# A change to a kernel

A Trainium2 kernel in Tile for eight cores. Each change is traced through the code before it is run; then its result is given, and at the end why.

## The inputs

From the reference program:

~~~python
kernel_name = 'mk_flamingo_gated_d1_seqx_r4_5b9086'
~~~

The reference program's inputs, by name, type and shape, before any split over the cores:

~~~text
x: bfloat16 [4, 512, 256]
ctx_1024: bfloat16 [4, 512, 256]
g_xattn: bfloat16 [1]
g_ffn: bfloat16 [1]
L0_xattn_Wq: bfloat16 [256, 256]
L0_xattn_bq: bfloat16 [256]
L0_xattn_Wk: bfloat16 [256, 256]
L0_xattn_bk: bfloat16 [256]
L0_xattn_Wv: bfloat16 [256, 256]
L0_xattn_bv: bfloat16 [256]
L0_xattn_Wo: bfloat16 [256, 256]
L0_xattn_bo: bfloat16 [256]
L0_ffn_q_node_w: bfloat16 [15, 256]
L0_ffn_q_node_b: bfloat16 [15]
L0_ffn_q_w1: bfloat16 [16, 256, 64]
L0_ffn_q_b1: bfloat16 [16, 64]
L0_ffn_q_w2: bfloat16 [16, 64, 256]
L0_ffn_q_b2: bfloat16 [16, 256]
L0_ffn_k_node_w: bfloat16 [15, 256]
L0_ffn_k_node_b: bfloat16 [15]
L0_ffn_k_w1: bfloat16 [16, 256, 64]
L0_ffn_k_b1: bfloat16 [16, 64]
L0_ffn_k_w2: bfloat16 [16, 64, 256]
L0_ffn_k_b2: bfloat16 [16, 256]
L0_ffn_v_node_w: bfloat16 [15, 256]
L0_ffn_v_node_b: bfloat16 [15]
L0_ffn_v_w1: bfloat16 [16, 256, 64]
L0_ffn_v_b1: bfloat16 [16, 64]
L0_ffn_v_w2: bfloat16 [16, 64, 256]
L0_ffn_v_b2: bfloat16 [16, 256]
~~~

## The kernel

This version passes the check below.

~~~python
from contextlib import ExitStack
import ml_dtypes
import numpy as np
import concourse.bass as bass
from concourse import mybir
from concourse.kernels.custom_comms.operand import DstId, get_peer_info, remote_transfer
from concourse.libnrt import PhysicalAddress, logical_to_physical_core_id
F32 = mybir.dt.float32
F16 = mybir.dt.float16
BF = mybir.dt.bfloat16
ACT = mybir.ActivationFunctionType
ALU = mybir.AluOpType
AX = mybir.AxisListType
BIG = 2.0**100
SHIFT = -16 * float(np.log(2.0))
NODE_POS = {"k": 0, "v": 32, "q": 64}
def input_shard_spec():
    b = ("core_a", "core_b")
    return {"x": (b, None, None), "ctx_1024": (b, None, None)}
def _tree_matrix():
    rows = np.zeros((16, 16), np.float32)
    for leaf in range(16):
        node = leaf + 15
        rights = 0
        while node > 0:
            parent = (node - 1) // 2
            right = node == 2 * parent + 2
            rows[parent, leaf] = 1.0 if right else -1.0
            rights += int(right)
            node = parent
        rows[15, leaf] = -rights
    return rows
def kernel(tc, ins, outs):
    nc = tc.nc
    out = outs[0]
    PE, V, S, G, SP = nc.tensor, nc.vector, nc.scalar, nc.gpsimd, nc.sync
    tree = _tree_matrix()
    bf = ml_dtypes.bfloat16
    def u16(m):
        return np.ascontiguousarray(m).view(np.uint16).reshape(128, -1)
    rm = np.zeros((128, 2), np.float32)
    for h in range(8):
        rm[16 * h : 16 * h + 16, h % 2] = 1.0
    c1 = np.concatenate([u16(np.eye(128).astype(bf)), u16(np.eye(128, dtype=np.float16)), u16(rm)], axis=1)
    c_1 = nc.inline_tensor(c1.view(bf), name="c_1")
    pl = np.zeros((128, 96), np.float16)
    nb = np.zeros((128, 2), bf)
    pm = np.zeros((96, 1024), bf)
    for n in NODE_POS.values():
        pl[n : n + 16, n : n + 16] = tree
        pl[n + 15, n + 16] = 1.0
        nb[n + 15] = 1.0
        pm[n : n + 16] = np.repeat(np.eye(16), 64, axis=1) * -BIG
    c2 = np.zeros((2, 128, 418), np.uint16)
    for p in range(2):
        mt = (np.arange(128)[:, None] <= 2 * np.arange(64)[None, :] + p).astype(bf)
        c2[p] = np.concatenate([u16(mt), u16(pl), u16(nb), u16(np.eye(128, dtype=np.float32))], axis=1)
    c_2 = nc.inline_tensor(c2.view(bf), name="c_2")
    c_pm = nc.inline_tensor(pm, name="c_pm")
    mk = np.zeros((2, 128, 256), np.float32)
    for p in range(2):
        mk[p] = np.where(np.arange(256)[None, :] <= 2 * np.arange(128)[:, None] + p, 0.0, -1e30)
    c_mask = nc.inline_tensor(mk, name="c_mask")
    par = nc.sync.snap(nc.sync.partition_id() % 2)
    para = nc.scalar.snap(nc.scalar.partition_id() % 2)
    with (
        tc.sbuf_pool(name="w", bufs=1) as W,
        tc.sbuf_pool(name="wk", bufs=2) as WK,
        tc.psum_pool(name="ps", bufs=3) as PS,
        tc.psum_pool(name="po", bufs=1) as PO,
    ):
        idle = W.tile([128, 512], BF, name="idle")
        V.memset(idle[:], 0.0)
        kvpeer = W.tile([128, 2, 2, 256], F16, name="kvpeer")
        every = W.tile([128, 2, 8, 256], BF, name="every")
        def sb(shape, dt, name, src=None):
            t = W.tile(shape, dt, name=name)
            if src is not None:
                SP.dma_start(out=t[:], in_=src)
            return t
        wraw = {}
        def loadw(n):
            wraw[n] = sb([128, 2, 256], BF, n + "_raw", ins["L0_xattn_" + n].rearrange("(t p) d -> p t d", p=128))
        cs1 = sb([128, 260], BF, "cs1", c_1[:, :])
        idbf = cs1[:, 0:128]
        id16 = cs1[:, 128:256].bitcast(F16)
        rowm = cs1[:, 256:260].bitcast(F32)
        x_sb = sb([128, 2, 256], BF, "x_sb")
        xv = ins["x"].rearrange("b (t q two) d -> two b q t d", t=2, two=2)
        S.dma_start(out=x_sb[:], in_=xv[bass.ds(para, 1), 0])
        bcb = W.tile([128, 4], BF, name="bcb")
        S.dma_start(out=bcb[:, 0:2], in_=ins["L0_xattn_bq"].rearrange("(t p) -> p t", p=128))
        S.dma_start(out=bcb[:, 2:4], in_=ins["L0_xattn_bk"].rearrange("(t p) -> p t", p=128))
        loadw("Wq")
        loadw("Wk")
        ctx_sb = sb([128, 4, 256], BF, "ctx_sb", ins["ctx_1024"][0].rearrange("(t p) d -> p t d", p=128))
        loadw("Wv")
        warm = W.tile([128, 2], F32, name="warm")
        V.memset(warm[:], 0.0)
        S.activation(warm[:, 0:1], warm[:, 1:2], ACT.Exp)
        bvb = sb([128, 256], BF, "bvb", ins["L0_xattn_bv"][:].unsqueeze(0).to_broadcast([128, 256]))
        gg = W.tile([128, 2], BF, name="gg")
        SP.dma_start(out=gg[:, 0:1], in_=ins["g_xattn"][:].unsqueeze(0).to_broadcast([128, 1]))
        SP.dma_start(out=gg[:, 1:2], in_=ins["g_ffn"][:].unsqueeze(0).to_broadcast([128, 1]))
        bob = sb([128, 256], BF, "bob", ins["L0_xattn_bo"][:].unsqueeze(0).to_broadcast([128, 256]))
        cs2 = sb([128, 418], BF, "cs2")
        SP.dma_start(out=cs2[:], in_=c_2[bass.ds(par, 1)][0])
        maskT = cs2[:, 0:64]
        pleaf = cs2[0:96, 64:160].bitcast(F16)
        nbc = cs2[0:96, 160:161]
        id32 = cs2[:, 162:418].bitcast(F32)
        V.memset(every[:], 0.0)
        loadw("Wo")
        nw_raw = W.tile([96, 256], BF, name="nw_raw")
        V.memset(nw_raw[:], 0.0)
        for n, o in NODE_POS.items():
            SP.dma_start(out=nbc[o : o + 15, :], in_=ins[f"L0_ffn_{n}_node_b"][:].unsqueeze(1))
            SP.dma_start(out=nw_raw[o : o + 15, :], in_=ins[f"L0_ffn_{n}_node_w"][:, :])
        pm_s = sb([96, 1024], BF, "pm_s", c_pm[:, :])
        b2_s = W.tile([96, 3, 256], BF, name="b2_s")
        V.memset(b2_s[:], 0.0)
        w1, w2, w1raw = {}, {}, {}
        for i, (n, o) in enumerate(NODE_POS.items()):
            w1r = sb([128, 16, 128], BF, "w1r" + n, ins[f"L0_ffn_{n}_w1"].rearrange("l (p e) h -> p l (e h)", e=2))
            w1[n] = W.tile([128, 2, 16, 64], BF, name="w1" + n)
            w1raw[n] = w1r
            SP.dma_start(out=pm_s[o + 16 : o + 17, :], in_=ins[f"L0_ffn_{n}_b1"].rearrange("l h -> (l h)").unsqueeze(0))
            SP.dma_start(out=b2_s[o : o + 16, i, :], in_=ins[f"L0_ffn_{n}_b2"][:, :])
            w2[n] = sb([128, 8, 256], BF, "w2" + n, ins[f"L0_ffn_{n}_w2"].rearrange("(m l) h o -> (l h) m o", l=2))
        phalf = W.tile([128, 2], F32, name="phalf")
        G.memset(phalf[:], -0.5)
        shift = W.tile([128, 1], F32, name="shift")
        G.memset(shift[:], SHIFT)
        PT = [W.tile([128, 2 * t + 2, 16, 128], BF, name=f"PT{t}") for t in range(2)]
        for t in range(2):
            G.memset(PT[t][:, 2 * t + 1, :, 0:64], 0.0)
        V16 = W.tile([128, 4, 16, 17], F16, name="V16")
        G.memset(V16[:, :, :, 16:17], 1.0)
        nsel = W.tile([96, 2, 3, 128], F16, name="nsel")
        G.memset(nsel[:], 0.0)
        def ps(dt=F32, n=512):
            return PS.tile([128, n], dt, tag="m", name="m")
        def fill(n, w=256):
            p = ps()
            for _ in range(n):
                PE.matmul(p[:, 0:w], lhsT=idle[:, 0:128], rhs=idle[:, 0:w], start=True, stop=True)
        wT = {}
        def transw(n, copy):
            p = ps(BF, 1024)
            for dc in range(2):
                for oc in range(2):
                    PE.transpose(p[:, dc * 256 + oc * 128 : dc * 256 + (oc + 1) * 128], wraw[n][:, oc, dc * 128 : (dc + 1) * 128], idbf[:])
            wT[n] = W.tile([128, 2, 256], BF, name=n + "_T")
            copy(wT[n][:], p[:, 0:512].rearrange("p (a b) -> p a b", a=2))
        def layernorm(src, dst, t):
            st = WK.tile([128, 6], F32, name="st")
            ag = WK.tile([128, 2], F32, name="ag")
            rs = WK.tile([128, 1], F32, name="rs")
            V.bn_stats(st[:], src[:, t, :])
            V.bn_aggr(ag[:], st[:])
            V.tensor_scalar(rs[:], ag[:, 1:2], 1e-5, None, op0=ALU.add)
            G.tensor_tensor(rs[:], rs[:], phalf[:, 0:1], op=ALU.pow)
            V.tensor_scalar(dst[:, t, :], src[:, t, :], ag[:, 0:1], rs[:, 0:1], op0=ALU.subtract, op1=ALU.mult)
        xn = W.tile([128, 2, 256], F16, name="xn")
        xst = W.tile([128, 2, 6], F32, name="xst")
        xag = W.tile([128, 2, 2], F32, name="xag")
        xrs = W.tile([128, 2], F32, name="xrs")
        bcol = W.tile([128, 4], F32, name="bcol")
        bqm = W.tile([128, 2, 2], F32, name="bqm")
        xnT = W.tile([128, 2, 256], F16, name="xnT")
        Q32 = W.tile([128, 2, 2, 256], F16, name="Q32")
        ctxT = W.tile([128, 2, 512], BF, name="ctxT")
        KT = W.tile([128, 2, 512], F16, name="KT")
        tg = W.tile([128, 2], F32, name="tg")
        xb = W.tile([128, 2, 256], F32, name="xb")
        tgbo = W.tile([128, 256], F32, name="tgbo")
        nbn = W.tile([96, 1], F32, name="nbn")
        def arrange(n, half):
            ls = slice(8 * half, 8 * half + 8)
            G.tensor_copy(w1[n][:, :, ls], w1raw[n][:, ls].rearrange("p l (e h) -> p e l h", e=2))
        def x_norm():
            for t in range(2):
                V.bn_stats(xst[:, t], x_sb[:, t, :])
                V.bn_aggr(xag[:, t], xst[:, t])
            V.tensor_scalar(xrs[:], xag[:, :, 1], 1e-5, None, op0=ALU.add)
            G.tensor_tensor(xrs[:], xrs[:], phalf[:], op=ALU.pow)
        def x_apply(t):
            V.tensor_scalar(xn[:, t, :], x_sb[:, t, :], xag[:, t, 0:1], xrs[:, t : t + 1], op0=ALU.subtract, op1=ALU.mult)
        def ctx_transpose():
            for dc in range(2):
                p = ps(BF, 1024)
                for t in range(4):
                    PE.transpose(p[:, t * 128 : (t + 1) * 128], ctx_sb[:, t, dc * 128 : (dc + 1) * 128], idbf[:])
                (V.tensor_copy if dc else S.copy)(ctxT[:, dc], p[:, 0:512])
        def keys(half, gs):
            hs = slice(half * 256, half * 256 + 256)
            for g in gs:
                p = ps()
                for dc in range(2):
                    PE.matmul(p[:, 0:256], lhsT=wT["Wk"][:, dc, g * 128 : (g + 1) * 128], rhs=ctxT[:, dc, hs], start=dc == 0, stop=dc == 1)
                if half:
                    V.tensor_scalar(KT[:, g, hs], p[:, 0:256], bcol[:, 2 + g : 3 + g], None, op0=ALU.add)
                else:
                    S.activation(KT[:, g, hs], p[:, 0:256], ACT.Identity, bias=bcol[:, 2 + g : 3 + g])
        def qtrans(t):
            ts = slice(t * 128, (t + 1) * 128)
            p = ps(F16, 1024)
            for dc in range(2):
                PE.transpose(p[:, dc * 128 : (dc + 1) * 128], xn[:, t, dc * 128 : (dc + 1) * 128], id16[:])
            V.tensor_copy(xnT[:, :, ts], p[:, 0:256].rearrange("p (a b) -> p a b", a=2))
        def queries(t, g):
            ts = slice(t * 128, (t + 1) * 128)
            p = ps()
            for dc in range(2):
                PE.matmul(p[:, 0:128], lhsT=wT["Wq"][:, dc, g * 128 : (g + 1) * 128], rhs=xnT[:, dc, ts], start=dc == 0, stop=dc == 1)
            if t == 0:
                V.tensor_scalar(Q32[:, g, 0, ts], p[:, 0:128], bcol[:, g : g + 1], rowm[:, 0:1], op0=ALU.add, op1=ALU.mult)
                S.activation(Q32[:, g, 1, ts], p[:, 0:128], ACT.Identity, bias=bqm[:, 1, g : g + 1], scale=rowm[:, 1:2])
            else:
                q = WK.tile([128, 128], F16, name="q16")
                V.tensor_scalar(q[:], p[:, 0:128], bcol[:, g : g + 1], None, op0=ALU.add)
                for hh in range(2):
                    G.tensor_scalar(Q32[:, g, hh, ts], q[:], rowm[:, hh : hh + 1], None, op0=ALU.mult)
        def vals(kbs):
            for kb in kbs:
                p = ps()
                for dc in range(2):
                    PE.matmul(p[:, 0:256], lhsT=ctxT[:, dc, kb * 128 : (kb + 1) * 128], rhs=wT["Wv"][:, dc, :], start=dc == 0, stop=dc == 1)
                V.tensor_tensor(V16[:, kb, :, 0:16], p[:, 0:256].rearrange("p (h d) -> p h d", h=16), bvb[:].rearrange("p (h d) -> p h d", h=16), op=ALU.add)
        idx = {"k": 0, "v": 1, "q": 2}
        O16 = W.tile([128, 2, 256], F16, name="O16")
        x1 = W.tile([128, 2, 256], F32, name="x1")
        z = W.tile([128, 2, 256], F32, name="z")
        zh = W.tile([128, 2, 2, 128], F16, name="zh")
        zl = W.tile([128, 2, 2, 128], F16, name="zl")
        sel = W.tile([96, 2, 128], F16, name="sel")
        nwT = W.tile([128, 2, 96], BF, name="nwT")
        def node_weights():
            p = ps(BF, 1024)
            nwv = nw_raw.rearrange("n (p e) -> n e p", e=2)
            for e in range(2):
                PE.transpose(p[:, e * 96 : (e + 1) * 96], nwv[:, e, :], idbf[0:96, 0:96])
            V.tensor_copy(nwT[:], p[:, 0:192].rearrange("p (a b) -> p a b", a=2))
        def heads(j):
            r, g, hh = j // 4, j // 2 % 2, j % 2
            return 8 * g + 2 * r + hh
        def scores(t, ST, order, aa):
            for kb in order:
                q0 = 128 * t if kb < 2 * t + 1 else 128 * t + 64
                w = 128 * (t + 1) - q0
                for a in aa:
                    s = ST.tile([128, 1024], F32, tag="st", name="st")
                    for g in range(2):
                        for i in range(2):
                            r = 2 * a + i
                            rs = slice(32 * r, 32 * r + 32)
                            c0 = i * 512 + g * 2 * w
                            PE.matmul(s[:, c0 : c0 + 2 * w], lhsT=KT[rs, g, kb * 128 : (kb + 1) * 128], rhs=Q32[rs, g, :, q0 : q0 + w], start=True, stop=True)
                    dst = PT[t][:, kb, 8 * a : 8 * a + 8, 128 - w : 128]
                    src = s.rearrange("p (i x) -> p i x", i=2)[:, :, 0 : 4 * w].rearrange("p i (h q) -> p i h q", h=4)
                    S.activation(dst.rearrange("p (i h) q -> p i h q", i=2), src, ACT.Exp, bias=shift[:, 0:1], scale=0.25)
                    yield
                    if kb >= 2 * t:
                        dd = PT[t][:, kb, 8 * a : 8 * a + 8, (kb - 2 * t) * 64 : (kb - 2 * t) * 64 + 64]
                        V.tensor_tensor(dd, dd, maskT[:].unsqueeze(1).to_broadcast([128, 8, 64]), op=ALU.mult)
                    yield
        rcs = W.tile([128, 2, 16], F32, name="rcs")
        def normalize(t, o):
            V.reciprocal(rcs[:, t], o[:, :, 16])
            V.tensor_tensor(O16[:, t, :].rearrange("p (h d) -> p h d", h=16), o[:, :, 0:16], rcs[:, t].unsqueeze(2).to_broadcast([128, 16, 16]), op=ALU.mult)
        flag = W.tile([1, 1], mybir.dt.int32, name="flag")
        def guard():
            ge = WK.tile([128, 32], F32, name="ge")
            rv = rcs.rearrange("p t h -> p (t h)")
            V.tensor_scalar(ge[:], rv, 2.0**-110, None, op0=ALU.is_ge)
            V.scalar_tensor_tensor(ge[:], rv, 2.0**100, ge[:], op0=ALU.is_le, op1=ALU.mult)
            ok = WK.tile([128, 2], F32, name="ok")
            G.memset(ok[:, 1:2], 1.0)
            V.tensor_reduce(ok[:, 0:1], ge[:], axis=AX.X, op=ALU.min)
            yield
            p = ps()
            PE.matmul(p[0:1, 0:1], lhsT=ok[:, 0:1], rhs=ok[:, 1:2], start=True, stop=True)
            V.tensor_copy(flag[:], p[0:1, 0:1])
            yield
        def attend_with_max():
            mask = W.tile([128, 256], F32, name="mask")
            SP.dma_start(out=mask[:], in_=c_mask[bass.ds(par, 1)][0])
            quad = W.tile([128, 4], F32, name="quad")
            V.memset(quad[:], 0.0)
            for r in range(4):
                V.memset(quad[32 * r : 32 * r + 32, r : r + 1], 1.0)
            with tc.For_i(0, 16) as h:
                g, r, hh = h // 8, h % 8 // 2, h % 2
                qh = WK.tile([128, 256], F16, name="qh")
                qv = Q32.rearrange("p g h q -> p (g h) q")
                V.tensor_copy(qh[:], qv[:, bass.ds(g * 2 + hh, 1)].rearrange("p o q -> p (o q)"))
                m = WK.tile([128, 1], F32, name="mh")
                V.tensor_copy(m[:], quad[:, bass.ds(r, 1)])
                V.tensor_scalar(qh[:], qh[:], m[:, 0:1], None, op0=ALU.mult)
                kh = WK.tile([128, 512], F16, name="kh")
                V.tensor_copy(kh[:], KT[:, bass.ds(g, 1)].rearrange("p o k -> p (o k)"))
                vh = WK.tile([128, 4, 17], F16, name="vh")
                V.tensor_copy(vh[:], V16[:, :, bass.ds(h, 1)].rearrange("p k o d -> p k (o d)"))
                for t in range(2):
                    nk = 256 * (t + 1)
                    p = ps()
                    PE.matmul(p[:, 0:nk], lhsT=qh[:, t * 128 : (t + 1) * 128], rhs=kh[:, 0:nk], start=True, stop=True)
                    s = WK.tile([128, 512], F32, name="s")
                    if t:
                        V.tensor_copy(s[:, 0:256], p[:, 0:256])
                    V.tensor_tensor(s[:, nk - 256 : nk], p[:, nk - 256 : nk], mask[:], op=ALU.add)
                    mx = WK.tile([128, 1], F32, name="mx")
                    V.tensor_reduce(mx[:], s[:, 0:nk], axis=AX.X, op=ALU.max, negate=True)
                    nmx = WK.tile([128, 1], F32, name="nmx")
                    V.tensor_scalar(nmx[:], mx[:], 0.25, None, op0=ALU.mult)
                    P = WK.tile([128, 512], F16, name="P")
                    S.activation(P[:, 0:nk], s[:, 0:nk], ACT.Exp, bias=nmx[:, 0:1], scale=0.25)
                    pt = ps(F16, 1024)
                    for kb in range(nk // 128):
                        PE.transpose(pt[:, kb * 128 : (kb + 1) * 128], P[:, kb * 128 : (kb + 1) * 128], id16[:])
                    Pt = WK.tile([128, 512], F16, name="Pt")
                    S.copy(Pt[:, 0:nk], pt[:, 0:nk])
                    o = PO.tile([128, 16, 17], F32, tag="o", name="o")
                    for kb in range(nk // 128):
                        PE.matmul(o[:, 0, :], lhsT=Pt[:, kb * 128 : (kb + 1) * 128], rhs=vh[:, kb, :], start=kb == 0, stop=kb == nk // 128 - 1)
                    rc = WK.tile([128, 1], F32, name="rc")
                    V.reciprocal(rc[:], o[:, 0, 16:17])
                    V.tensor_scalar(O16[:, t, bass.ds(h * 16, 16)], o[:, 0, 0:16], rc[:, 0:1], None, op0=ALU.mult)
        def values(t, order):
            o = PO.tile([128, 16, 17], F32, tag="o", name="o")
            for n, kb in enumerate(order):
                for j in range(16):
                    PE.matmul(o[:, heads(j), :], lhsT=PT[t][:, kb, j, :], rhs=V16[:, kb, heads(j), :], start=n == 0 and j == 0, stop=n == len(order) - 1 and j == 15, skip_group_check=True)
                    if j % 8 == 7:
                        yield
            normalize(t, o)
            yield
        def project(t):
            yield 3
            OT = WK.tile([128, 2, 128], F16, name="OT")
            p = ps(F16, 1024)
            for dc in range(2):
                PE.transpose(p[:, dc * 128 : (dc + 1) * 128], O16[:, t, dc * 128 : (dc + 1) * 128], id16[:])
            V.tensor_copy(OT[:], p[:, 0:256].rearrange("p (a b) -> p a b", a=2))
            yield 2
            p = ps()
            for dc in range(2):
                PE.matmul(p[:, 0:256], lhsT=OT[:, dc, :], rhs=wT["Wo"][:, dc, :], start=dc == 0, stop=dc == 1)
            V.scalar_tensor_tensor(x1[:, t, :], p[:, 0:256], tg[:, 0:1], xb[:, t, :], op0=ALU.mult, op1=ALU.add)
            layernorm(x1, z, t)
            yield 9
            zv = z[:, t, :].rearrange("n (p e) -> n e p", e=2)
            p = ps()
            for e in range(2):
                PE.transpose(p[:, e * 128 : (e + 1) * 128], zv[:, e, :], id32[:])
            pz = p[:, 0:256].rearrange("p (a b) -> p a b", a=2)
            V.tensor_copy(zh[:, t], pz)
            V.tensor_tensor(zl[:, t], pz, zh[:, t], op=ALU.subtract)
            yield 3
            p = ps()
            for e in range(2):
                PE.matmul(p[0:96, 0:128], lhsT=nwT[:, e, :], rhs=zh[:, t, e, :], start=e == 0, stop=False)
            yield 2
            for e in range(2):
                PE.matmul(p[0:96, 0:128], lhsT=nwT[:, e, :], rhs=zl[:, t, e, :], start=False, stop=e == 1)
            bits = WK.tile([96, 128], F16, name="bits")
            V.tensor_scalar(bits[:], p[0:96, 0:128], nbn[:, 0:1], None, op0=ALU.is_ge)
            yield 2
            p = ps()
            PE.matmul(p[0:96, 0:128], lhsT=pleaf[:], rhs=bits[:], start=True, stop=True)
            for n, o in NODE_POS.items():
                V.tensor_scalar(nsel[o : o + 32, t, idx[n], :], p[o : o + 32, 0:128], 0.0, None, op0=ALU.not_equal)
            V.tensor_scalar(sel[:, t, :], p[0:96, 0:128], 0.0, None, op0=ALU.is_equal)
        KV2 = [W.tile([128, 2, 256], F16, name=f"KV2_{t}") for t in range(2)]
        Q2 = W.tile([128, 2, 2, 128], F16, name="Q2")
        evac = [0]
        def relu(dst, src):
            evac[0] += 1
            if evac[0] % 2:
                V.tensor_scalar(dst, src, 0.0, None, op0=ALU.max)
            else:
                S.activation(dst, src, ACT.Relu)
        hpool = []
        def hidden(n, t, hT):
            for half in range(2):
                p = hpool[0].tile([128, 512], F32, tag="h", name="h")
                for mm in range(4):
                    m = 4 * half + mm
                    sl = p[:, mm * 128 : (mm + 1) * 128]
                    for e in range(2):
                        PE.matmul(sl, lhsT=w1[n][:, e, 2 * m : 2 * m + 2, :].rearrange("p l h -> p (l h)"), rhs=zh[:, t, e, :], start=e == 0, stop=False)
                    PE.matmul(sl, lhsT=pm_s[:, m * 128 : (m + 1) * 128], rhs=nsel[:, t, idx[n], :], start=False, stop=True)
                    if mm == 3:
                        relu(hT[:, 4 * half : 4 * half + 4, :], p.rearrange("p (a b) -> p a b", a=4))
                    yield
        def leaves(n, t, hT):
            i = idx[n]
            p = ps()
            if n == "v":
                for m in range(8):
                    PE.matmul(p[:, 0:256], lhsT=hT[:, m, :], rhs=w2[n][:, m, :], start=m == 0, stop=False)
                    if m % 2:
                        yield
                PE.matmul(p[:, 0:256], lhsT=sel[:, t, :], rhs=b2_s[:, i, :], start=False, stop=True)
                V.tensor_copy(KV2[t][:, 1, :], p[:, 0:256])
            else:
                for oc in range(2):
                    sl = p[:, oc * 128 : (oc + 1) * 128]
                    for m in range(8):
                        PE.matmul(sl, lhsT=w2[n][:, m, oc * 128 : (oc + 1) * 128], rhs=hT[:, m, :], start=m == 0, stop=False)
                        if m % 4 == 3:
                            yield
                    PE.matmul(sl, lhsT=b2_s[:, i, oc * 128 : (oc + 1) * 128], rhs=sel[:, t, :], start=False, stop=True)
                if n == "k":
                    V.tensor_copy(KV2[t][:, 0, :], p[:, 0:256])
                else:
                    V.tensor_copy(Q2[:, t], p[:, 0:256].rearrange("p (a b) -> p a b", a=2))
        pend = [None]
        def second():
            if pend[0] is not None and next(pend[0], "end") == "end":
                pend[0] = None
        def pipeline(work, flush=True):
            for n, t, hT in work:
                g = hidden(n, t, hT)
                for c in range(8):
                    next(g)
                    if c == 7:
                        next(g, None)
                    yield
                    for _ in range(2 if c >= 4 else 0):
                        if pend[0] is not None:
                            second()
                            yield
                while pend[0] is not None:
                    second()
                    yield
                pend[0] = leaves(n, t, hT)
            while flush and pend[0] is not None:
                second()
                yield
        def new_hT():
            return WK.tile([128, 8, 128], F16, name="hT", bufs=6)
        def merge(main, side):
            for n in side:
                for _ in range(n):
                    next(main, None)
            for _ in main:
                pass
        fin = W.tile([128, 2, 256], BF, name="fin")
        hctx = ExitStack()
        with tc.collective(replica_groups=[list(range(8))], shared_outs=[kvpeer[:], every[:]], sems=4) as cc:
            def send(to, mask_n, sem, src, dst_of):
                for arm in tc.SwitchCoreId([mybir.EngineType.Pool], n=128):
                    rank = arm.logical % 8
                    base = arm.logical - rank
                    peer = PhysicalAddress.from_phys(logical_to_physical_core_id(base + to(rank), arm.node_id_4, trn_type="TRN2"))
                    info = get_peer_info(arm.pa, peer)
                    eng = [e for e in range(16) if info.peer_dma_mask >> e & 1][:mask_n]
                    cc.remote_dma_fused(
                        [remote_transfer(dst_ids=[DstId(rid=peer.rid, pnc=peer.pnc)], dma_engine_mask=sum(1 << e for e in eng), remote_sem=cc.sems[sem].sem, src=src, dst=dst_of(rank))]
                    )
            with tc.manual_schedule(engines={mybir.EngineType.PE, mybir.EngineType.Activation, mybir.EngineType.DVE, mybir.EngineType.Pool}):
                fill(11)
                transw("Wq", S.copy)
                x_norm()
                V.tensor_copy(bcol[:], bcb[:])
                for c in range(2):
                    V.tensor_scalar(bqm[:, c], bcol[:, 0:2], rowm[:, c : c + 1], None, op0=ALU.mult)
                fill(3)
                transw("Wk", S.copy)
                ctx_transpose()
                x_apply(0)
                fill(2)
                keys(0, (0,))
                qtrans(0)
                fill(2)
                queries(0, 0)
                queries(0, 1)
                keys(0, (1,))
                x_apply(1)
                S.activation(tg[:], gg[:], ACT.Tanh)
                G.tensor_scalar(nbn[:], nbc, -1.0, None, op0=ALU.mult)
                with tc.psum_pool(name="st", bufs=2) as ST:
                    order = [0, 2, 3, 1]
                    v0, v1 = values(0, [0, 1]), values(1, order)
                    pj = project(0)
                    def go(g, n=1):
                        for _ in range(n):
                            next(g, None)
                    def xbias(t):
                        if t == 0:
                            G.tensor_scalar(tgbo[:], bob[:], tg[:, 0:1], None, op0=ALU.mult)
                        G.tensor_tensor(xb[:, t, :], tgbo[:], x_sb[:, t, :], op=ALU.add)
                    s0a, s0b = scores(0, ST, [0, 1], (0,)), scores(0, ST, [0, 1], (1,))
                    s1 = [scores(1, ST, order, (a,)) for a in range(2)]
                    go(s0a)
                    go(s0b)
                    qtrans(1)
                    transw("Wv", V.tensor_copy)
                    fill(2)
                    queries(1, 0)
                    queries(1, 1)
                    go(s0a)
                    fill(2)
                    go(s0a)
                    vals((0, 1))
                    go(s0b)
                    keys(1, (0,))
                    go(s0b)
                    xbias(0)
                    fill(2)
                    keys(1, (1,))
                    go(v0, 2)
                    go(s1[0])
                    go(s0a)
                    go(s0b)
                    fill(2)
                    go(v0, 3)
                    go(s1[1])
                    transw("Wo", V.tensor_copy)
                    vals((2,))
                    go(pj, 2)
                    go(s1[0])
                    vals((3,))
                    fill(2)
                    go(s1[0])
                    arrange("k", 0)
                    go(pj)
                    go(s1[1])
                    go(s1[1])
                    node_weights()
                    fill(3)
                    go(s1[0])
                    go(s1[0])
                    xbias(1)
                    go(v1, 2)
                    go(pj)
                    arrange("k", 1)
                    go(s1[1])
                    go(s1[1])
                    go(pj)
                    go(v1, 2)
                    go(pj)
                    go(s1[0])
                    go(s1[0])
                    go(pj)
                    go(s1[1])
                    go(s1[1])
                    arrange("v", 0)
                    arrange("v", 1)
                    go(v1, 2)
                    go(v1, 3)
                H = hctx.enter_context(tc.psum_pool(name="h", bufs=4))
                hpool.append(H)
                p1, gd = project(1), guard()
                def before():
                    yield next(p1)
                    step = next(p1)
                    next(gd)
                    yield step
                    next(p1)
                    arrange("q", 0)
                    arrange("q", 1)
                    yield 4
                    next(gd)
                hk, hv = new_hT(), new_hT()
                merge(pipeline([("k", 0, hk), ("v", 0, hv)], flush=False), before())
            safe = nc.values_load(flag[0:1, 0:1], min_val=0, max_val=128)
            with tc.If(safe < 128):
                attend_with_max()
                for t in range(2):
                    again = project(t)
                    for _ in range(8 if t == 0 else 3):
                        next(again, None)
                for g in (hidden("k", 0, hk), leaves("k", 0, hk), hidden("v", 0, hv)):
                    for _ in g:
                        pass
            with tc.manual_schedule(engines={mybir.EngineType.PE, mybir.EngineType.Activation, mybir.EngineType.DVE, mybir.EngineType.Pool}):
                def after():
                    yield 1
                    for _ in range(3):
                        yield next(p1, 0)
                merge(pipeline([("q", 0, new_hT())], flush=False), after())
                for _ in p1:
                    pass
                for _ in pipeline([("k", 1, new_hT()), ("v", 1, new_hT())]):
                    pass
            hctx.close()
            send(lambda r: r ^ 1, 16, 0, KV2[0][:], lambda r: kvpeer[:, 0])
            send(lambda r: r ^ 1, 16, 1, KV2[1][:], lambda r: kvpeer[:, 1])
            cc.wait_inc(cc.sems[0], 16, acquire=[kvpeer[:, 0]])
            cc.wait_inc(cc.sems[1], 16, acquire=[kvpeer[:, 1]])
            kv = [KV2[0][:], KV2[1][:], kvpeer[:, 0], kvpeer[:, 1]]
            def softmax2(t):
                p = ps()
                for j in range(4):
                    for oc in range(2):
                        PE.matmul(p[:, j * 128 : (j + 1) * 128], lhsT=Q2[:, t, oc, :], rhs=kv[j][:, 0, oc * 128 : (oc + 1) * 128], start=oc == 0, stop=oc == 1)
                mx = WK.tile([128, 1], F32, name="mx2")
                V.tensor_reduce(mx[:], p[:], axis=AX.X, op=ALU.max, negate=True)
                nmx = WK.tile([128, 1], F32, name="nmx2")
                V.tensor_scalar(nmx[:], mx[:], 0.0625, None, op0=ALU.mult)
                P2 = WK.tile([128, 512], F16, name="P2")
                den = WK.tile([128, 1], F32, name="den2")
                S.activation(P2[:], p[:], ACT.Exp, bias=nmx[:, 0:1], scale=0.0625, accum_out=den[:, 0:1])
                yield
                pt = ps(F16, 1024)
                for j in range(4):
                    PE.transpose(pt[:, j * 128 : (j + 1) * 128], P2[:, j * 128 : (j + 1) * 128], id16[:])
                PT2 = WK.tile([128, 512], F16, name="PT2")
                for hh in range(2):
                    hs = slice(hh * 256, (hh + 1) * 256)
                    (V.tensor_copy if hh else S.copy)(PT2[:, hs], pt[:, hs])
                rs = WK.tile([128, 1], F32, name="rs2")
                V.reciprocal(rs[:], den[:])
                rt = WK.tile([128, 1], F32, name="rt2")
                V.tensor_tensor(rt[:], rs[:], tg[:, 1:2], op=ALU.mult)
                yield
                po = ps()
                for j in range(4):
                    PE.matmul(po[:, 0:256], lhsT=PT2[:, j * 128 : (j + 1) * 128], rhs=kv[j][:, 1, :], start=j == 0, stop=j == 3)
                V.scalar_tensor_tensor(fin[:, t, :], po[:, 0:256], rt[:, 0:1], x1[:, t, :], op0=ALU.mult, op1=ALU.add)
                yield
            with tc.manual_schedule(engines={mybir.EngineType.PE}), tc.psum_pool(name="h2", bufs=2) as H:
                hpool[0] = H
                s0, s1 = softmax2(0), softmax2(1)
                next(s0)
                for _ in pipeline([("q", 1, new_hT())]):
                    pass
                next(s1)
                next(s0)
                next(s0)
                next(s1)
                next(s1)
            ov = out.rearrange("b (t q two) d -> t q b (two d)", t=2, two=2)
            for t in range(2):
                send(lambda r: 0, 8, 2 + t, fin[:, t, :], lambda r: every[:, t, r, :])
            ov = out.rearrange("b (t q two) d -> t q b (two d)", t=2, two=2)
            for t in range(2):
                for arm in tc.SwitchCoreId([mybir.EngineType.Pool], n=128):
                    if arm.logical % 8 == 0:
                        cc.wait_inc(cc.sems[2 + t], 64, acquire=[every[:, t]])
                SP.dma_start(out=ov[t], in_=every[:, t].rearrange("q (b two) d -> q b (two d)", two=2))
~~~

## The check

Each version is built for the chip and then run in the instruction-level simulator with its race detector on. The run must end, and the outputs must be finite and agree with the reference within bounds. A version can fail by a data race, a semaphore race, a deadlock, NaN or inf, wrong values, a read of memory that it has not written, or a refusal by the build. The simulator fills memory that was never written with NaN and refuses most reads of bytes that still belong to an earlier tile. Tile gives a tile its slot at its first write; tiles of one tag take their slots in the order in which the code first writes them, while other ready work may be reordered; a deadlock over slots is found when the kernel is built. The race detector takes semaphore waits and drains, with what follows from them, as order. Queue order serves between TensorE's matmuls and transposes, except in the row-tile case below; on another engine it does not order a compute instruction's write after an earlier compute instruction's read, whatever the distance. It also counts as data races, when nothing orders them, two engines on one PSUM bank and 32-partition quadrant, reads included; two matmuls from different row tiles of one tiling mode into one bank and quadrant; and two Pool instructions in which different Q7 cores both read or both write the same 16 partitions, the cores being counted from each operand's start partition. A wait on an engine's compute instruction covers its earlier compute instructions. Most reads of SBUF or PSUM bytes last written under another tensor's name are refused, padding included.

## Change 1, to the kernel above

~~~diff
--- before.py
+++ after.py
@@ -61,8 +61,7 @@
     for p in range(2):
         mk[p] = np.where(np.arange(256)[None, :] <= 2 * np.arange(128)[:, None] + p, 0.0, -1e30)
     c_mask = nc.inline_tensor(mk, name="c_mask")
-    par = nc.sync.snap(nc.sync.partition_id() % 2)
-    para = nc.scalar.snap(nc.scalar.partition_id() % 2)
+    par = nc.scalar.snap(nc.scalar.partition_id() % 2)
     with (
         tc.sbuf_pool(name="w", bufs=1) as W,
         tc.sbuf_pool(name="wk", bufs=2) as WK,
@@ -87,10 +86,16 @@
         rowm = cs1[:, 256:260].bitcast(F32)
         x_sb = sb([128, 2, 256], BF, "x_sb")
         xv = ins["x"].rearrange("b (t q two) d -> two b q t d", t=2, two=2)
-        S.dma_start(out=x_sb[:], in_=xv[bass.ds(para, 1), 0])
+        S.dma_start(out=x_sb[:], in_=xv[bass.ds(par, 1), 0])
         bcb = W.tile([128, 4], BF, name="bcb")
         S.dma_start(out=bcb[:, 0:2], in_=ins["L0_xattn_bq"].rearrange("(t p) -> p t", p=128))
         S.dma_start(out=bcb[:, 2:4], in_=ins["L0_xattn_bk"].rearrange("(t p) -> p t", p=128))
+        cs2 = sb([128, 418], BF, "cs2")
+        S.dma_start(out=cs2[:], in_=c_2[bass.ds(par, 1)][0])
+        maskT = cs2[:, 0:64]
+        pleaf = cs2[0:96, 64:160].bitcast(F16)
+        nbc = cs2[0:96, 160:161]
+        id32 = cs2[:, 162:418].bitcast(F32)
         loadw("Wq")
         loadw("Wk")
         ctx_sb = sb([128, 4, 256], BF, "ctx_sb", ins["ctx_1024"][0].rearrange("(t p) d -> p t d", p=128))
@@ -98,35 +103,41 @@
         warm = W.tile([128, 2], F32, name="warm")
         V.memset(warm[:], 0.0)
         S.activation(warm[:, 0:1], warm[:, 1:2], ACT.Exp)
+        nw_raw = W.tile([96, 256], BF, name="nw_raw")
+        V.memset(nw_raw[:], 0.0)
+        b2_s = W.tile([96, 3, 256], BF, name="b2_s")
+        V.memset(b2_s[:], 0.0)
+        V.memset(every[:], 0.0)
+        w1, w2, w1raw = {}, {}, {}
+        def load1(n):
+            w1raw[n] = sb([128, 16, 128], BF, "w1r" + n, ins[f"L0_ffn_{n}_w1"].rearrange("l (p e) h -> p l (e h)", e=2))
+            w1[n] = W.tile([128, 2, 16, 64], BF, name="w1" + n)
+        def load2(n):
+            w2[n] = sb([128, 8, 256], BF, "w2" + n, ins[f"L0_ffn_{n}_w2"].rearrange("(m l) h o -> (l h) m o", l=2))
+        def loadb(i, n):
+            o = NODE_POS[n]
+            SP.dma_start(out=pm_s[o + 16 : o + 17, :], in_=ins[f"L0_ffn_{n}_b1"].rearrange("l h -> (l h)").unsqueeze(0))
+            SP.dma_start(out=b2_s[o : o + 16, i, :], in_=ins[f"L0_ffn_{n}_b2"][:, :])
+        load1("k")
         bvb = sb([128, 256], BF, "bvb", ins["L0_xattn_bv"][:].unsqueeze(0).to_broadcast([128, 256]))
         gg = W.tile([128, 2], BF, name="gg")
         SP.dma_start(out=gg[:, 0:1], in_=ins["g_xattn"][:].unsqueeze(0).to_broadcast([128, 1]))
-        SP.dma_start(out=gg[:, 1:2], in_=ins["g_ffn"][:].unsqueeze(0).to_broadcast([128, 1]))
         bob = sb([128, 256], BF, "bob", ins["L0_xattn_bo"][:].unsqueeze(0).to_broadcast([128, 256]))
-        cs2 = sb([128, 418], BF, "cs2")
-        SP.dma_start(out=cs2[:], in_=c_2[bass.ds(par, 1)][0])
-        maskT = cs2[:, 0:64]
-        pleaf = cs2[0:96, 64:160].bitcast(F16)
-        nbc = cs2[0:96, 160:161]
-        id32 = cs2[:, 162:418].bitcast(F32)
-        V.memset(every[:], 0.0)
         loadw("Wo")
-        nw_raw = W.tile([96, 256], BF, name="nw_raw")
-        V.memset(nw_raw[:], 0.0)
+        load2("k")
+        for n, o in NODE_POS.items():
+            SP.dma_start(out=nw_raw[o : o + 15, :], in_=ins[f"L0_ffn_{n}_node_w"][:, :])
         for n, o in NODE_POS.items():
             SP.dma_start(out=nbc[o : o + 15, :], in_=ins[f"L0_ffn_{n}_node_b"][:].unsqueeze(1))
-            SP.dma_start(out=nw_raw[o : o + 15, :], in_=ins[f"L0_ffn_{n}_node_w"][:, :])
+        load1("v")
         pm_s = sb([96, 1024], BF, "pm_s", c_pm[:, :])
-        b2_s = W.tile([96, 3, 256], BF, name="b2_s")
-        V.memset(b2_s[:], 0.0)
-        w1, w2, w1raw = {}, {}, {}
-        for i, (n, o) in enumerate(NODE_POS.items()):
-            w1r = sb([128, 16, 128], BF, "w1r" + n, ins[f"L0_ffn_{n}_w1"].rearrange("l (p e) h -> p l (e h)", e=2))
-            w1[n] = W.tile([128, 2, 16, 64], BF, name="w1" + n)
-            w1raw[n] = w1r
-            SP.dma_start(out=pm_s[o + 16 : o + 17, :], in_=ins[f"L0_ffn_{n}_b1"].rearrange("l h -> (l h)").unsqueeze(0))
-            SP.dma_start(out=b2_s[o : o + 16, i, :], in_=ins[f"L0_ffn_{n}_b2"][:, :])
-            w2[n] = sb([128, 8, 256], BF, "w2" + n, ins[f"L0_ffn_{n}_w2"].rearrange("(m l) h o -> (l h) m o", l=2))
+        loadb(0, "k")
+        load2("v")
+        loadb(1, "v")
+        load1("q")
+        load2("q")
+        loadb(2, "q")
+        SP.dma_start(out=gg[:, 1:2], in_=ins["g_ffn"][:].unsqueeze(0).to_broadcast([128, 1]))
         phalf = W.tile([128, 2], F32, name="phalf")
         G.memset(phalf[:], -0.5)
         shift = W.tile([128, 1], F32, name="shift")
@@ -208,19 +219,16 @@
             for dc in range(2):
                 PE.transpose(p[:, dc * 128 : (dc + 1) * 128], xn[:, t, dc * 128 : (dc + 1) * 128], id16[:])
             V.tensor_copy(xnT[:, :, ts], p[:, 0:256].rearrange("p (a b) -> p a b", a=2))
-        def queries(t, g):
+        def queries(t, g, on_act=False):
             ts = slice(t * 128, (t + 1) * 128)
             p = ps()
             for dc in range(2):
                 PE.matmul(p[:, 0:128], lhsT=wT["Wq"][:, dc, g * 128 : (g + 1) * 128], rhs=xnT[:, dc, ts], start=dc == 0, stop=dc == 1)
-            if t == 0:
-                V.tensor_scalar(Q32[:, g, 0, ts], p[:, 0:128], bcol[:, g : g + 1], rowm[:, 0:1], op0=ALU.add, op1=ALU.mult)
-                S.activation(Q32[:, g, 1, ts], p[:, 0:128], ACT.Identity, bias=bqm[:, 1, g : g + 1], scale=rowm[:, 1:2])
-            else:
-                q = WK.tile([128, 128], F16, name="q16")
-                V.tensor_scalar(q[:], p[:, 0:128], bcol[:, g : g + 1], None, op0=ALU.add)
-                for hh in range(2):
-                    G.tensor_scalar(Q32[:, g, hh, ts], q[:], rowm[:, hh : hh + 1], None, op0=ALU.mult)
+            for hh in range(2):
+                if on_act:
+                    S.activation(Q32[:, g, hh, ts], p[:, 0:128], ACT.Identity, bias=bqm[:, hh, g : g + 1], scale=rowm[:, hh : hh + 1])
+                else:
+                    V.tensor_scalar(Q32[:, g, hh, ts], p[:, 0:128], bcol[:, g : g + 1], rowm[:, hh : hh + 1], op0=ALU.add, op1=ALU.mult)
         def vals(kbs):
             for kb in kbs:
                 p = ps()
@@ -244,26 +252,22 @@
         def heads(j):
             r, g, hh = j // 4, j // 2 % 2, j % 2
             return 8 * g + 2 * r + hh
-        def scores(t, ST, order, aa):
-            for kb in order:
-                q0 = 128 * t if kb < 2 * t + 1 else 128 * t + 64
-                w = 128 * (t + 1) - q0
-                for a in aa:
-                    s = ST.tile([128, 1024], F32, tag="st", name="st")
-                    for g in range(2):
-                        for i in range(2):
-                            r = 2 * a + i
-                            rs = slice(32 * r, 32 * r + 32)
-                            c0 = i * 512 + g * 2 * w
-                            PE.matmul(s[:, c0 : c0 + 2 * w], lhsT=KT[rs, g, kb * 128 : (kb + 1) * 128], rhs=Q32[rs, g, :, q0 : q0 + w], start=True, stop=True)
-                    dst = PT[t][:, kb, 8 * a : 8 * a + 8, 128 - w : 128]
-                    src = s.rearrange("p (i x) -> p i x", i=2)[:, :, 0 : 4 * w].rearrange("p i (h q) -> p i h q", h=4)
-                    S.activation(dst.rearrange("p (i h) q -> p i h q", i=2), src, ACT.Exp, bias=shift[:, 0:1], scale=0.25)
-                    yield
-                    if kb >= 2 * t:
-                        dd = PT[t][:, kb, 8 * a : 8 * a + 8, (kb - 2 * t) * 64 : (kb - 2 * t) * 64 + 64]
-                        V.tensor_tensor(dd, dd, maskT[:].unsqueeze(1).to_broadcast([128, 8, 64]), op=ALU.mult)
-                    yield
+        def score(t, kb, a, ST):
+            q0 = 128 * t if kb < 2 * t + 1 else 128 * t + 64
+            w = 128 * (t + 1) - q0
+            s = ST.tile([128, 1024], F32, tag="st", name="st")
+            for g in range(2):
+                for i in range(2):
+                    r = 2 * a + i
+                    rs = slice(32 * r, 32 * r + 32)
+                    c0 = i * 512 + g * 2 * w
+                    PE.matmul(s[:, c0 : c0 + 2 * w], lhsT=KT[rs, g, kb * 128 : (kb + 1) * 128], rhs=Q32[rs, g, :, q0 : q0 + w], start=True, stop=True)
+            dst = PT[t][:, kb, 8 * a : 8 * a + 8, 128 - w : 128]
+            src = s.rearrange("p (i x) -> p i x", i=2)[:, :, 0 : 4 * w].rearrange("p i (h q) -> p i h q", h=4)
+            S.activation(dst.rearrange("p (i h) q -> p i h q", i=2), src, ACT.Exp, bias=shift[:, 0:1], scale=0.25)
+        def causal(t, kb, a):
+            dd = PT[t][:, kb, 8 * a : 8 * a + 8, (kb - 2 * t) * 64 : (kb - 2 * t) * 64 + 64]
+            V.tensor_tensor(dd, dd, maskT[:].unsqueeze(1).to_broadcast([128, 8, 64]), op=ALU.mult)
         rcs = W.tile([128, 2, 16], F32, name="rcs")
         def normalize(t, o):
             V.reciprocal(rcs[:, t], o[:, :, 16])
@@ -284,7 +288,7 @@
             yield
         def attend_with_max():
             mask = W.tile([128, 256], F32, name="mask")
-            SP.dma_start(out=mask[:], in_=c_mask[bass.ds(par, 1)][0])
+            S.dma_start(out=mask[:], in_=c_mask[bass.ds(par, 1)][0])
             quad = W.tile([128, 4], F32, name="quad")
             V.memset(quad[:], 0.0)
             for r in range(4):
@@ -471,84 +475,71 @@
                 ctx_transpose()
                 x_apply(0)
                 fill(2)
-                keys(0, (0,))
+                keys(0, (0, 1))
                 qtrans(0)
                 fill(2)
                 queries(0, 0)
-                queries(0, 1)
-                keys(0, (1,))
+                queries(0, 1, True)
                 x_apply(1)
-                S.activation(tg[:], gg[:], ACT.Tanh)
-                G.tensor_scalar(nbn[:], nbc, -1.0, None, op0=ALU.mult)
+                S.activation(tg[:, 0:1], gg[:, 0:1], ACT.Tanh)
                 with tc.psum_pool(name="st", bufs=2) as ST:
-                    order = [0, 2, 3, 1]
-                    v0, v1 = values(0, [0, 1]), values(1, order)
+                    v0, v1 = values(0, [0, 1]), values(1, [0, 2, 3, 1])
                     pj = project(0)
                     def go(g, n=1):
                         for _ in range(n):
                             next(g, None)
-                    def xbias(t):
-                        if t == 0:
-                            G.tensor_scalar(tgbo[:], bob[:], tg[:, 0:1], None, op0=ALU.mult)
+                    score(0, 0, 0, ST)
+                    G.tensor_scalar(tgbo[:], bob[:], tg[:, 0:1], None, op0=ALU.mult)
+                    for t in range(2):
                         G.tensor_tensor(xb[:, t, :], tgbo[:], x_sb[:, t, :], op=ALU.add)
-                    s0a, s0b = scores(0, ST, [0, 1], (0,)), scores(0, ST, [0, 1], (1,))
-                    s1 = [scores(1, ST, order, (a,)) for a in range(2)]
-                    go(s0a)
-                    go(s0b)
+                    arrange("k", 0)
+                    score(0, 0, 1, ST)
+                    transw("Wv", V.tensor_copy)
                     qtrans(1)
-                    transw("Wv", V.tensor_copy)
                     fill(2)
+                    score(0, 1, 0, ST)
                     queries(1, 0)
                     queries(1, 1)
-                    go(s0a)
+                    causal(0, 0, 0)
+                    vals((0, 1))
+                    score(0, 1, 1, ST)
+                    causal(0, 0, 1)
+                    keys(1, (0, 1))
+                    go(v0, 2)
+                    score(1, 0, 0, ST)
+                    causal(0, 1, 0)
                     fill(2)
-                    go(s0a)
-                    vals((0, 1))
-                    go(s0b)
-                    keys(1, (0,))
-                    go(s0b)
-                    xbias(0)
-                    fill(2)
-                    keys(1, (1,))
-                    go(v0, 2)
-                    go(s1[0])
-                    go(s0a)
-                    go(s0b)
-                    fill(2)
+                    score(1, 0, 1, ST)
+                    causal(0, 1, 1)
                     go(v0, 3)
-                    go(s1[1])
                     transw("Wo", V.tensor_copy)
                     vals((2,))
+                    score(1, 2, 0, ST)
                     go(pj, 2)
-                    go(s1[0])
                     vals((3,))
-                    fill(2)
-                    go(s1[0])
-                    arrange("k", 0)
                     go(pj)
-                    go(s1[1])
-                    go(s1[1])
+                    G.tensor_scalar(nbn[:], nbc, -1.0, None, op0=ALU.mult)
+                    arrange("k", 1)
+                    arrange("v", 0)
+                    score(1, 2, 1, ST)
                     node_weights()
                     fill(3)
-                    go(s1[0])
-                    go(s1[0])
-                    xbias(1)
+                    go(v1, 2)
+                    score(1, 3, 0, ST)
+                    causal(1, 2, 0)
+                    go(pj)
+                    score(1, 3, 1, ST)
+                    causal(1, 2, 1)
                     go(v1, 2)
                     go(pj)
-                    arrange("k", 1)
-                    go(s1[1])
-                    go(s1[1])
+                    score(1, 1, 0, ST)
+                    causal(1, 3, 0)
                     go(pj)
+                    score(1, 1, 1, ST)
+                    causal(1, 3, 1)
+                    arrange("v", 1)
                     go(v1, 2)
                     go(pj)
-                    go(s1[0])
-                    go(s1[0])
-                    go(pj)
-                    go(s1[1])
-                    go(s1[1])
-                    arrange("v", 0)
-                    arrange("v", 1)
-                    go(v1, 2)
                     go(v1, 3)
                 H = hctx.enter_context(tc.psum_pool(name="h", bufs=4))
                 hpool.append(H)
@@ -559,6 +550,7 @@
                     next(gd)
                     yield step
                     next(p1)
+                    S.activation(tg[:, 1:2], gg[:, 1:2], ACT.Tanh)
                     arrange("q", 0)
                     arrange("q", 1)
                     yield 4
~~~

### Trace

1. Hunks in order.
 - `par` becomes a scalar-engine register and `para` is gone.
 - `x_sb` and `cs2` load on the ACT queue with `par`.
 - The SP loads are regrouped through `load1`, `load2` and `loadb`; `gg[:, 1:2]` loads last, and the memsets of `nw_raw`, `b2_s` and `every` move up.
 - `queries` gains `on_act` and drops `q16` and its Pool multiplies.
 - The generator `scores` becomes plain `score` and `causal`.
 - The mask load in `attend_with_max` moves to ACT.
 - The first manual schedule is reordered, touching tags `m` (3 banks), `st` (2 slots of 2 banks) and `o` (1 bank).
 - Tanh of `tg` splits into two columns, the second in `before()`.

2. Register. Is any use of `par` left on SP, or any use of `para`? The three users are `x_sb`, `cs2` and `mask`, and all are now `S.dma_start`. The register and the issuing engine agree in each. The remaining SP loads have static addresses.

3. `cs2` is now written by an ACT DMA, and `nbc[o : o + 15, :]` by SP DMAs on top of it. Can a node-bias DMA land before the whole load and be overwritten? The Trainium skill says neither a queue nor an engine orders two DMAs; only the completion semaphore does. Both writes go through the one tile `cs2`, the `nbc` writes come later in the code, and Tile tracks write-after-write and emits the semaphore. Rows 15, 47 and 79 keep 1.0 from the table. `nbn` is read from `nbc` later in the code than both writes, so it gets the final bytes. `maskT` occupies columns 0:64 and `id32` 162:418, disjoint from column 160.

4. Names and first writes in the load block. `loadb` uses `pm_s`, assigned after the function is defined but before `loadb(0, "k")`; `b2_s` is memset before. `pm_s` comes from `c_pm`, then rows 16, 48 and 80 are overwritten by the three `loadb` calls. Are all three nodes served? `load1` k, v, q; `load2` k, v, q; `loadb` (0,k), (1,v), (2,q). These indices match `idx`. `nw_raw` is memset before its three DMAs. `gg` gets both columns.

5. `queries`. For t=0, g=0 and both t=1 calls, VectorE writes hh=0 and hh=1 with fp32 scalars `bcol` and `rowm`: (p + b)·m. With `on_act`, ACT computes `rowm*p + bqm[:, hh, g]`, and `bqm[:, c] = bcol[:, 0:2] * rowm[:, c]` holds b·m at [c, g]; for g=1 that is column 1. Same value. `bqm` has both c written earlier in the schedule. Each `p` now has a single reading engine, so no two reading engines meet in its bank. The output is SBUF F16, which is legal for both engines.

6. Is each input present before the first scores? `score(0, 0, 0, ST)` reads `KT[rs, g, 0:128]` for g=0,1 and `Q32[rs, g, :, 0:128]`. `keys(0, (0, 1))` wrote both g for keys 0:256; `queries(0, 0)` and `queries(0, 1, True)` wrote both g and both hh. `score(0, 1, a)`: q0=64, w=64, KT columns 128:256, present. `score(1, 0, 0)`: q0=128, w=128, needing `queries(1, *)`, which follow `x_apply(1)` and `qtrans(1)`. `score(1, 2, 0)` needs KT 256:384, written by `keys(1, (0, 1))` earlier. `score(1, 3, a)`: q0=192, w=64. `score(1, 1, a)`: w=128. All twelve calls are there.

7. Is a causal multiply lost? The old condition was kb >= 2t. The new calls are (0,0), (0,1), (1,2), (1,3), each with a=0 and a=1: eight, each after its own `score`. For (1,3) the columns are 64:128, exactly where Exp wrote; columns 0:64 are Pool's zero. None is missing or doubled.

8. Value generators. `v0` has 4 matmul halves plus normalize. `go(v0, 2)` covers kb 0 after `causal(0, 0, 0)`, `causal(0, 0, 1)` and `vals((0, 1))`; `go(v0, 3)` covers kb 1 after `causal(0, 1, 0)` and `causal(0, 1, 1)`, then normalizes. `v1` follows 0, 2, 3, 1.
 - First `go(v1, 2)`: kb 0, after `score(1, 0, 1)`.
 - Second: kb 2, after `causal(1, 2, 1)` and `vals((2,))`.
 - Third: kb 3, after `causal(1, 3, 1)` and `vals((3,))`.
 - `go(v1, 3)`: kb 1, after `score(1, 1, 1)`, then normalize. Sum 2+2+2+3 = 9, complete.

9. Slots. Tag `o` has one slot: `v0` normalizes before `v1` first writes. Tag `st`: the calls alternate a=0, a=1, and each tile's only reader, the Exp, sits in the same call; the third tile waits for the first Exp. No wait points forward in the written order. In a tile, i selects the bank (`c0 = i * 512 + ...`) and r=2a+i the row tile, so one bank sees one row tile; the next tenant waits for the ACT read, which itself waited for the matmuls. Banks: 4 + 3 + 1 = 8.

10. `pj` has seven segments: 2+1+1+1+1+1 = 7 calls. Segment 2 (`OT`) follows normalize of t=0. Segment 3 needs `wT["Wo"]`, `xb[:, 0]` and `tg[:, 0:1]`, all earlier. Segment 5 needs `nwT`, from `node_weights()` earlier, and leaves an `m` tile open; between it and segment 6 come only `score(1, 1, 0)` and `causal(1, 3, 0)`, neither of which takes tag `m`. Segment 6 needs `nbn`, set after segment 3. Segment 7 completes `sel` and `nsel` before the k hidden pass.

11. Pool. `tgbo` now follows `tg[:, 0:1]` and `bob`; the two `xb` adds follow. All operands start at partition 0, so each Q7 core keeps its own 16 partitions. `arrange` k0, k1, v0, v1 all come before the pipeline; q0 and q1 stay in `before()`.

12. Is `tg[:, 1:2]` always written before `softmax2`? `merge` iterates `side` to its end, so `before()` reaches the Tanh line. Its source is the last SP load, a tracked dependency. The fallback path reads only column 0.

13. `guard` reads both halves of `rcs`; `v1` normalized before the `st` pool closed, and `v0` much earlier. The `h` pool then takes the `st` banks, written by matmul with start before any read.

14. Weighing. No fault was met. The riskiest new access is the ACT-queue load of `cs2` under SP's `nbc` writes, closed by both going through tile `cs2` in code order, so Tile waits on completion. Next is the late `tg[:, 1:2]`, closed by `for n in side:` running `before()` out. The forecast is that the version should pass.

Verdict before the run: it passes the check (chance of passing: 90 in 100).

### Result

The version passed the check.

## Why change 1 passed

A near version read memory that it had not written, or went out of bounds:

~~~text
concourse.bass_interp.WorkerFailure: Worker process crashed during simulation: 1 (exit code 1), 2 (exit code 1), 3 (exit code 1), 4 (exit code 1), 5 (exit code 1), 6 (exit code 1), 7 (exit code 1), 8 (exit code 1)
Worker 1 raised RuntimeError: Attempt to read data for sbuf tensor sel_206 (id: 59) accessed memory that's uninitialized
(The other workers' errors are in this exception's `raised`, and on stderr.)
~~~

From that version to this one:

~~~diff
--- before.py
+++ after.py
@@ -540,4 +540,5 @@
                     arrange("v", 1)
                     go(v1, 2)
+                    go(pj)
                     go(v1, 3)
                 H = hctx.enter_context(tc.psum_pool(name="h", bufs=4))
~~~

`project(0)` is a generator with six yields, so seven calls run it to its end, and only the last segment writes `sel[:, t, :]` and the three `nsel` slices for t=0. Nothing drains `pj` afterwards, unlike `for _ in p1:`, so a missing call raises no error. The hand-placed calls therefore have to add up. They do: `go(pj, 2)` and five single `go(pj)`, which is 7.

The line that holds it is the `go(pj)` between the last `go(v1, 2)` and `go(v1, 3)`. The near version lacks exactly that line and stops at six calls, after `bits`. Its first missing write is the pleaf matmul with its compares. `nsel` was cleared by `G.memset(nsel[:], 0.0)`, so reading it would not be refused, but `sel` has no memset. The message names the uninitialized tensor `sel_206`. The reader is likely `leaves("k", 0, hk)`, with `rhs=sel[:, t, :]`, which `pipeline` reaches inside `merge`.

The deciding rule, that memory must be written before it is read, comes from the check's description and the message; the count comes from the code.

On a chip. No chip run of this version is shown, and a pass in the simulator leaves that open.

The trace in hindsight. The trace counted the calls in step 10: "2+1+1+1+1+1 = 7", with "Segment 7 completes `sel` and `nsel` before the k hidden pass". Recounted against the yields of `project`, that is right, and it is the very line the near version lacks. The final step ranked `cs2` and `tg[:, 1:2]` as riskier, but the count had already closed the real one. The other tallies also hold: 12 scores, 8 causal multiplies, 5 calls on `v0`, 9 on `v1`, 8 banks. The pass settles, in the simulator only, the doubts on `nbc` over `cs2` and on the late Tanh.

To carry over. When a change rearranges hand-placed calls to a generator that is never drained, count the calls against its yields, plus one if work follows the last yield, and check which tile written only in the last segment has no memset to hide a missing call.
